# Adjacency max layer, masked eight-head attention and residual layer norms

A Trainium2 kernel in Tile, and a series of changes to it. Each change is traced through the code, then its result is given.

The kernel handles 128 batches in 32 groups of four: an adjacency matmul with row max and layer norm, then masked eight-head attention, output projection and two more norms. The q, k and v projections of a group, and its output projection except in the last two groups, are 2 x 2 block products with seven multiplications (`p1` to `p7`), using operand sums from `left_sums` and weight differences from `weight_sums`. TensorE does matmuls and transposes into eight PSUM banks, ScalarE copies, exponentials and normalisations, VectorE sums, maxima and statistics, and GpSimd small scalars and some adds. The work is a list of events sorted by (slot, step), closed by a hand-ordered `tail` for the last batches. A final loop ties each instruction to the one before it on its engine, so each engine keeps code order, while tile slots and data dependences order the engines against each other.

## The reference

~~~python
import numpy as np
import jax
import jax.numpy as jnp
def _softmax(x, axis=-1):
    return jax.nn.softmax(x, axis=axis)
def _gelu(x):
    return jax.nn.gelu(x, approximate=True)
def _silu(x):
    return jax.nn.silu(x)
def _sigmoid(x):
    return jax.nn.sigmoid(x)
def _layernorm(x, axis=-1, eps=1e-5):
    m = jnp.mean(x, axis=axis, keepdims=True)
    v = jnp.var(x, axis=axis, keepdims=True)
    return (x - m) / jnp.sqrt(v + eps)
def _scatter_add(tgt, idx, src, axis=0):
    return tgt.at[idx].add(src)
def _segment_sum(src, seg, n):
    return jax.ops.segment_sum(src, seg, n)
kernel_name = 'mk_adj_resnorm_d2_adj_512_871908'
def setup_inputs(seed: int = 0):
    np.random.seed(seed)
    _w = jnp.asarray
    def _rec_inputs():
        import jax
        import jax.numpy as jnp
        _gk = jax.random.key(seed)
        x = -0.001547 + 1.001 * jax.random.normal(jax.random.fold_in(_gk, 1), (128, 128, 512), jnp.float32)
        _a = jax.random.bernoulli(jax.random.fold_in(_gk, 2), 0.0625, (128, 128))
        _a = jnp.logical_or(_a, jnp.swapaxes(_a, -1, -2))
        _a = jnp.logical_or(_a, jnp.eye(128, dtype=bool))
        _af = _a.astype(jnp.float32)
        _af = _af * jax.random.uniform(jax.random.fold_in(_gk, 3), (128, 128), jnp.float32, 0.05, 0.237401)
        adj = _af
        return x, adj
    x, adj = _rec_inputs()
    def _L0_gnn_setup():
        import jax, jax.numpy as jnp
        import numpy as np
        key = jax.random.key(seed)
        k1, k2, k3, k4 = jax.random.split(key, 4)
        B, D, N = (4, 128, 512)
        scale = 1.0 / np.sqrt(2 * D)
        x = jax.random.normal(k1, (B, D, N), dtype=jnp.float32)
        W1 = jax.random.normal(k2, (D, D), dtype=jnp.float32) * scale
        W2 = jax.random.normal(k3, (D, D), dtype=jnp.float32) * scale
        b = jax.random.normal(k4, (D,), dtype=jnp.float32) * scale
        return {'x': x, 'W1': W1, 'W2': W2, 'b': b}
    _L0_gnn_all = _L0_gnn_setup()
    _L0_gnn_in = {k: v for k, v in _L0_gnn_all.items() if k in ('b', )}
    del _L0_gnn_all
    def _L1_gnn_setup():
        import jax, jax.numpy as jnp
        import numpy as np
        B, N, D, H = (16, 1025, 512, 8)
        LN_EPS = 1e-05
        def _make_mask(key, n):
            n_proto = n - 1
            adj = jax.random.bernoulli(key, 0.03, (n_proto, n_proto)).astype(jnp.float32)
            adj = jnp.clip(adj + adj.T + jnp.eye(n_proto, dtype=jnp.float32), 0.0, 1.0)
            mask = jnp.zeros((n, n), dtype=jnp.float32)
            mask = mask.at[0, :].set(1.0).at[:, 0].set(1.0)
            mask = mask.at[1:, 1:].set(adj)
            return mask
        key = jax.random.key(seed)
        ks = jax.random.split(key, 7)
        s = 1.0 / np.sqrt(D)
        return {'x': jax.random.normal(ks[0], (B, N, D), dtype=jnp.float32), 'w_qkv': jax.random.uniform(ks[1], (D, 3 * D), dtype=jnp.float32, minval=-s, maxval=s), 'w_proj': jax.random.uniform(ks[2], (D, D), dtype=jnp.float32, minval=-s, maxval=s), 'b_proj': jnp.zeros((D,), dtype=jnp.float32), 'ln_gamma': jnp.ones((D,), dtype=jnp.float32), 'ln_beta': jnp.zeros((D,), dtype=jnp.float32), 'attn_mask': _make_mask(ks[3], N)}
    _L1_gnn_all = _L1_gnn_setup()
    _L1_gnn_in = {k: v for k, v in _L1_gnn_all.items() if k in ('w_qkv', 'w_proj', 'b_proj', 'ln_gamma', 'ln_beta', )}
    del _L1_gnn_all
    return {
        "x": x,
        "adj": adj,
        "L0_gnn_b": _L0_gnn_in["b"],
        "L1_gnn_w_qkv": _L1_gnn_in["w_qkv"],
        "L1_gnn_w_proj": _L1_gnn_in["w_proj"],
        "L1_gnn_b_proj": _L1_gnn_in["b_proj"],
        "L1_gnn_ln_gamma": _L1_gnn_in["ln_gamma"],
        "L1_gnn_ln_beta": _L1_gnn_in["ln_beta"],
    }
def reference(x, adj, L0_gnn_b, L1_gnn_w_qkv, L1_gnn_w_proj, L1_gnn_b_proj, L1_gnn_ln_gamma, L1_gnn_ln_beta):
    import jax
    import jax.numpy as jnp
    def _L0_gnn_ref(x, W1, W2, b):
        import jax, jax.numpy as jnp
        import numpy as np
        A = jnp.einsum('od,bdn->bon', W1, x)
        C = jnp.einsum('od,bdn->bon', W2, x) + b[None, :, None]
        pre = A[:, :, None, :] + (C - A)[:, :, :, None]
        out = jnp.max(jax.nn.relu(pre), axis=-1)
        return out
    def _L1_gnn_ref(x, w_qkv, w_proj, b_proj, ln_gamma, ln_beta, attn_mask):
        import jax, jax.numpy as jnp
        import numpy as np
        B, N, D, H = (16, 1025, 512, 8)
        LN_EPS = 1e-05
        def _make_mask(key, n):
            n_proto = n - 1
            adj = jax.random.bernoulli(key, 0.03, (n_proto, n_proto)).astype(jnp.float32)
            adj = jnp.clip(adj + adj.T + jnp.eye(n_proto, dtype=jnp.float32), 0.0, 1.0)
            mask = jnp.zeros((n, n), dtype=jnp.float32)
            mask = mask.at[0, :].set(1.0).at[:, 0].set(1.0)
            mask = mask.at[1:, 1:].set(adj)
            return mask
        b, n, d = x.shape
        hd = d // H
        scale = hd ** (-0.5)
        qkv = (x @ w_qkv).reshape(b, n, 3, H, hd).transpose(2, 0, 3, 1, 4)
        q, k, v = (qkv[0], qkv[1], qkv[2])
        attn = jnp.einsum('bhnd,bhmd->bhnm', q, k) * scale
        attn = jnp.where(attn_mask[None, None] == 0, -jnp.inf, attn)
        attn = jax.nn.softmax(attn, axis=-1)
        o = jnp.einsum('bhnm,bhmd->bhnd', attn, v).transpose(0, 2, 1, 3).reshape(b, n, d)
        o = o @ w_proj + b_proj
        mu = jnp.mean(o, axis=-1, keepdims=True)
        var = jnp.mean(jnp.square(o - mu), axis=-1, keepdims=True)
        ln = (o - mu) * jax.lax.rsqrt(var + LN_EPS) * ln_gamma + ln_beta
        return o + ln
    x = _layernorm(x + _L0_gnn_ref(x, adj, adj, L0_gnn_b), axis=-1)
    x = _layernorm(x + _L1_gnn_ref(x, L1_gnn_w_qkv, L1_gnn_w_proj, L1_gnn_b_proj, L1_gnn_ln_gamma, L1_gnn_ln_beta, adj), axis=-1)
    return x
~~~

## The kernel

This version passes the check below.

~~~python
from contextlib import ExitStack
import concourse.bass as bass
import concourse.tile as tile
from concourse import mybir
from concourse.masks import make_identity
from concourse._compat import with_exitstack
FP = mybir.dt.float32
AF = mybir.ActivationFunctionType
ALU = mybir.AluOpType
AX = mybir.AxisListType
H = 8
EPS = 1e-5
MASKED = -1e30
ORDER = ("p1", "p7", "p5", "p6", "p2", "p4", "p3")
B11, T1, B21, B22, T2, T3, T4, KEPT = range(8)
B12 = {"q": T1, "k": T1, "v": T1, "o": KEPT}
RIGHT = {"p1": B11, "p2": B21, "p3": B22, "p4": T4, "p5": T1, "p6": T2, "p7": T3}
BANK = {"p1": "a", "p2": "a", "p7": "c", "p4": "c", "p5": "d", "p3": "d", "p6": "b"}
@with_exitstack
def tile_adj_resnorm_d2(
    ctx: ExitStack,
    tc: tile.TileContext,
    x: bass.AP,
    adj: bass.AP,
    b0: bass.AP,
    w_qkv: bass.AP,
    w_proj: bass.AP,
    b_proj: bass.AP,
    ln_gamma: bass.AP,
    ln_beta: bass.AP,
    out: bass.AP,
):
    nc = tc.nc
    B, T, D = x.shape
    P = 128
    G = 4
    assert T == P and D == 512 and B % G == 0
    NG = B // G
    KC = D // P
    HD = D // H
    HP = H // 2
    scale = HD ** -0.5
    HT = 2 * P
    const = ctx.enter_context(tc.tile_pool(name="const", bufs=1))
    xpool = ctx.enter_context(tc.tile_pool(name="xpool", bufs=17))
    half = ctx.enter_context(tc.tile_pool(name="half", bufs=3))
    work = ctx.enter_context(tc.tile_pool(name="work", bufs=1))
    small = ctx.enter_context(tc.tile_pool(name="small", bufs=6))
    ps_b = ctx.enter_context(tc.tile_pool(name="ps_b", bufs=1, space=bass.MemoryType.PSUM))
    ps_2 = ctx.enter_context(tc.tile_pool(name="ps_2", bufs=1, space=bass.MemoryType.PSUM))
    ps_1 = ctx.enter_context(tc.tile_pool(name="ps_1", bufs=2, space=bass.MemoryType.PSUM))
    xt = {}
    def load_x(b):
        xt[b] = xpool.tile([P, D], FP, tag="xt", name=f"xt_{b}")
        nc.sync.dma_start(xt[b], x[b])
    adj_sb = const.tile([P, P], FP, name="adj_sb")
    b0_sb = const.tile([P, 1], FP, name="b0_sb")
    ident = const.tile([P, P], FP, name="ident")
    make_identity(nc, ident)
    mhalf = const.tile([P, 1], FP, name="mhalf")
    nc.vector.memset(mhalf, -0.5)
    W = {}
    def load_w(name, src):
        w = const.tile([P, 8 if name == "o" else 7, 2, HT], FP, name=f"w_{name}")
        W[name] = w
        s = src.rearrange("(h c p) (d f) -> h p d c f", p=P, c=2, d=2)
        for h in range(2):
            for d in range(2):
                nc.sync.dma_start(w[:, B12[name] if (h, d) == (0, 1) else 2 * h + d], s[h, :, d])
    def weight_sums(name, engines, first=0):
        w, b12 = W[name], B12[name]
        todo = [(T3, B22, b12), (T1, b12, B11), (T2, B22, T1), (T4, B21, T2)]
        for e, (o, i0, i1) in zip(engines, todo[first:]):
            e.tensor_tensor(w[:, o], w[:, i0], w[:, i1], op=ALU.subtract)
    def load_row(vec, name):
        t = const.tile([P, D], FP, name=name)
        nc.sync.dma_start(t, bass.AP(tensor=vec.tensor, offset=vec.offset, ap=[[0, P], [1, D]]))
        return t
    wsrc = {n: w_qkv[:, i * D : (i + 1) * D] for i, n in enumerate(("q", "k", "v"))}
    wsrc["o"] = w_proj
    nc.sync.dma_start(adj_sb, adj)
    load_x(0)
    load_x(1)
    nc.sync.dma_start(b0_sb, b0.rearrange("(p o) -> p o", o=1))
    for b in range(2, G + 2):
        load_x(b)
    load_w("q", wsrc["q"])
    load_w("k", wsrc["k"])
    beta_sb = load_row(ln_beta, "beta_sb")
    load_w("v", wsrc["v"])
    load_x(G + 2)
    load_x(G + 3)
    load_w("o", wsrc["o"])
    bproj_sb = load_row(b_proj, "bproj_sb")
    gamma_sb = load_row(ln_gamma, "gamma_sb")
    adjT_ps = ps_1.tile([P, P], FP, tag="ps1", name="adjT_ps")
    nc.tensor.transpose(adjT_ps, adj_sb, ident)
    adjT = const.tile([P, P], FP, name="adjT")
    nc.scalar.copy(adjT, adjT_ps)
    mask = const.tile([P, P], FP, name="mask")
    mask_b = mask[:, None, :].to_broadcast([P, H, P])
    def stats(src, name):
        st = small.tile([P, 6], FP, tag="bnst", name=f"st_{name}")
        nc.vector.bn_stats(st, src)
        mv = small.tile([P, 2], FP, tag="mv", name=f"mv_{name}", bufs=8)
        nc.vector.bn_aggr(mv, st)
        return mv
    def rstd_of(mv, name):
        r = small.tile([P, 1], FP, tag="rstd", name=f"rstd_{name}", bufs=8)
        nc.gpsimd.tensor_scalar(r, mv[:, 1:2], EPS, None, op0=ALU.add)
        nc.gpsimd.tensor_tensor(r, r, mhalf, op=ALU.pow)
        return r
    norm0 = {}
    pa0 = {}
    def layer0_conv(b, ps=None):
        pa0[b] = ps_1.tile([P, D], FP, tag="ps1", name=f"pa_{b}") if ps is None else ps
        nc.tensor.matmul(pa0[b], adjT, xt[b], start=True, stop=True)
    def layer0_stats(b):
        mv = stats(xt[b], f"0_{b}")
        norm0[b] = mv, rstd_of(mv, f"0_{b}")
    def layer0_shift(b, eng=None):
        eng = eng or nc.gpsimd
        mv, rstd = norm0[b]
        r = small.tile([P, 1], FP, tag="r", name=f"r_{b}")
        nc.vector.tensor_reduce(r, pa0.pop(b), AX.X, ALU.max)
        eng.tensor_scalar(r, r, b0_sb, 0.0, op0=ALU.add, op1=ALU.max)
        m = small.tile([P, 1], FP, tag="m", name=f"m_{b}")
        eng.tensor_tensor(m, mv[:, 0:1], r, op=ALU.add)
        sh = small.tile([P, 1], FP, tag="sh", name=f"sh_{b}")
        eng.tensor_scalar(sh, r, m, rstd, op0=ALU.subtract, op1=ALU.mult)
        norm0[b] = rstd, sh
    def layer0_norm(b):
        rstd, sh = norm0.pop(b)
        nc.scalar.activation(xt[b], xt[b], AF.Identity, bias=sh, scale=rstd)
    xT = {}
    def transpose_x(b):
        h, j = b // 2, b % 2
        if h not in xT:
            xT[h] = half.tile([P, KC, HT], FP, tag="xT", name=f"xT_{h}")
        pt = ps_1.tile([P, KC, P], FP, tag="ps1", name=f"ptx_{b}")
        for c in range(KC):
            nc.tensor.transpose(pt[:, c, :], xt[b][:, c * P : (c + 1) * P], ident)
        nc.scalar.copy(xT[h][:, :, j * P : (j + 1) * P], pt)
    def add_beta(b):
        nc.gpsimd.tensor_tensor(xt[b], xt[b], beta_sb, op=ALU.add)
    lefts = {}
    def left_blocks(key, h0, h1):
        lefts[key] = {"p1": h0[:, 0:2, :], "p2": h0[:, 2:4, :], "a21": h1[:, 0:2, :], "p4": h1[:, 2:4, :]}
    def left_sums(key, eng=None):
        s = lefts[key]
        eng = eng or nc.vector
        def make(p, tag, i0, i1, op, bufs=1):
            s[p] = work.tile([P, 2, HT], FP, tag=tag, name=f"{tag}_{key[0]}{key[1]}", bufs=bufs)
            eng.tensor_tensor(s[p], s[i0], s[i1], op=op)
        make("p7", "s3", "p1", "a21", ALU.subtract)
        make("p5", "s1", "a21", "p4", ALU.add)
        make("p6", "s2", "p5", "p1", ALU.subtract)
        make("p3", "s4", "p2", "p6", ALU.subtract, bufs=2)
    class Block:
        def __init__(self, name, w, left, transposed, dst):
            self.name, self.w, self.left, self.transposed = name, W[w], left, transposed
            self.dst = dst
            self.bank, self.t = {}, {}
        def tmp(self, n):
            self.t[n] = work.tile([P, 2, HT], FP, tag=f"b{n}", name=f"b{n}_{self.name}")
            return self.t[n]
        def multiply(self, p):
            bank, first = BANK[p], BANK[p] not in self.bank
            if first:
                self.bank[bank] = ps_b.tile([P, 2, HT], FP, tag=f"bank_{bank}", name=f"ps{bank}_{self.name}")
            ps, a, w = self.bank[bank], self.left[p], self.w[:, RIGHT[p]]
            for c in range(2):
                cs = slice(c * P, (c + 1) * P)
                for kc in range(2):
                    lhsT, rhs = (w[:, kc, cs], a[:, kc, :]) if self.transposed else (a[:, kc, cs], w[:, kc, :])
                    nc.tensor.matmul(
                        ps[:, c, :], lhsT, rhs, start=(first and c == 0 and kc == 0),
                        stop=(c == 1 and kc == 1), skip_group_check=True,
                    )
        def step(self, p):
            self.multiply(p)
            bank, t = self.bank, self.t
            add = lambda o, i0, i1: nc.vector.tensor_tensor(o, i0, i1, op=ALU.add)
            if p == "p1":
                nc.scalar.copy(self.tmp("t1"), bank["a"])
            elif p == "p7":
                nc.scalar.copy(self.tmp("t7"), bank["c"])
            elif p == "p5":
                add(self.tmp("t57"), bank["d"], t["t7"])
            elif p == "p6":
                add(self.tmp("u2"), bank["b"], t["t1"])
                add(self.dst(1, 1), t["t57"], t["u2"])
            elif p == "p2":
                nc.scalar.copy(self.dst(0, 0), bank["a"])
            elif p == "p4":
                add(self.dst(1, 0), bank["c"], t["u2"])
            elif p == "p3":
                add(self.dst(0, 1), bank["d"], t["u2"])
    qT, kT, vv, oT, oo = {}, {}, {}, {}, {}
    def qk_block(name, store, g):
        for h in (2 * g, 2 * g + 1):
            store[h] = half.tile([P, KC, HT], FP, tag="qkv", name=f"{name}T_{h}", bufs=8)
        dst = lambda t, d: store[2 * g + t][:, 2 * d : 2 * d + 2, :]
        return Block(f"{name}{g}", name, lefts["x", g], True, dst)
    def row_block(name, w, store, left, g, tag, bufs):
        for h in (2 * g, 2 * g + 1):
            store[h] = half.tile([P, 2, D], FP, tag=tag, name=f"{name}_{h}", bufs=bufs)
        dst = lambda t, d: store[2 * g + t][:, :, d * HT : (d + 1) * HT]
        return Block(f"{name}{g}", w, left, False, dst)
    E = {}
    def scores(b):
        h, j = b // 2, b % 2
        ts = slice(j * P, (j + 1) * P)
        psc = ps_2.tile([P, 2, HP, P], FP, tag="ps2", name=f"psc_{b}")
        for hp in range(HP):
            for s in range(2):
                rs = slice(s * HD, (s + 1) * HD)
                nc.tensor.matmul(psc[:, s, hp, :], qT[h][rs, hp, ts], kT[h][rs, hp, ts], start=True, stop=True)
        e = work.tile([P, H, P], FP, tag="e", name=f"e_{b}", bufs=2)
        nc.vector.scalar_tensor_tensor(
            e, psc.rearrange("p s a m -> p (s a) m"), scale, mask_b, op0=ALU.mult, op1=ALU.add,
        )
        nmax = small.tile([P, H], FP, tag="nmax", name=f"nmax_{b}", bufs=2)
        nc.vector.tensor_reduce(nmax, e, AX.X, ALU.max, negate=True)
        E[b] = e, nmax
    def exps(b):
        e, nmax = E[b]
        sums = small.tile([P, H], FP, tag="sums", name=f"sums_{b}", bufs=2)
        for j in range(H):
            nc.scalar.activation(
                e[:, j, :], e[:, j, :], AF.Exp, bias=nmax[:, j : j + 1], accum_out=sums[:, j : j + 1],
            )
        E[b] = e, sums
    def normalize(b):
        e, sums = E[b]
        rsum = small.tile([P, H], FP, tag="rsum", name=f"rsum_{b}", bufs=2)
        nc.vector.reciprocal(rsum, sums)
        nc.vector.tensor_tensor(e, e, rsum[:, :, None].to_broadcast([P, H, P]), op=ALU.mult)
    eT = {}
    def transpose_e(b):
        e, _ = E.pop(b)
        ppt = ps_2.tile([P, H, P], FP, tag="ps2", name=f"ppt_{b}")
        for j in range(H):
            nc.tensor.transpose(ppt[:, j, :], e[:, j, :], ident)
        eT[b] = work.tile([P, H, P], FP, tag="eT", name=f"eT_{b}", bufs=2)
        nc.scalar.copy(eT[b], ppt)
    def attend(b):
        h, j = b // 2, b % 2
        if j == 0:
            oT[h] = half.tile([P, KC, HT], FP, tag="oT", name=f"oT_{h}")
        et = eT.pop(b)
        pav = ps_1.tile([P, HP, P], FP, tag="ps1", name=f"pav_{b}")
        for hp in range(HP):
            for s in range(2):
                hd = 2 * hp + s
                nc.tensor.matmul(
                    pav[s * HD : (s + 1) * HD, hp, :], vv[h][:, j, hd * HD : (hd + 1) * HD],
                    et[:, s * HP + hp, :], start=True, stop=True,
                )
        nc.scalar.copy(oT[h][:, :, j * P : (j + 1) * P], pav)
    F, PO = {}, {}
    on_pool = lambda b: B - 2 * G <= b < B - 1
    def end1(b):
        o = oo[b // 2][:, b % 2, :]
        nc.vector.tensor_tensor(o, PO.pop(b, o), bproj_sb, op=ALU.add)
        if on_pool(b):
            nc.gpsimd.tensor_tensor(xt[b], o, xt[b], op=ALU.add)
        mv = stats(o, f"1_{b}")
        F[b] = mv, rstd_of(mv, f"1_{b}")
    def end2(b):
        o = oo[b // 2][:, b % 2, :]
        mv, rstd = F[b]
        t = work.tile([P, D], FP, tag="t", name=f"t_{b}", bufs=2)
        y = xt[b]
        nc.vector.scalar_tensor_tensor(t, o, mv[:, 0:1], gamma_sb, op0=ALU.subtract, op1=ALU.mult)
        if not on_pool(b):
            nc.vector.tensor_tensor(y, o, y, op=ALU.add)
        nc.vector.scalar_tensor_tensor(y, t, rstd, y, op0=ALU.mult, op1=ALU.add)
        mv2 = stats(y, f"2_{b}")
        rstd2 = rstd_of(mv2, f"2_{b}")
        sh = small.tile([P, 1], FP, tag="sh2", name=f"sh2_{b}")
        nc.gpsimd.tensor_scalar(sh, mv2[:, 0:1], rstd2, -1.0, op0=ALU.mult, op1=ALU.mult)
        F[b] = rstd2, sh
    def end3(b):
        rstd2, sh = F.pop(b)
        y = xt.pop(b)
        nc.scalar.activation(y, y, AF.Identity, bias=sh, scale=rstd2)
        nc.sync.dma_start(out[b], y)
    def plain_o(b):
        h, j = b // 2, b % 2
        if h not in oo:
            oo[h] = half.tile([P, 2, D], FP, tag="o", name=f"o_{h}")
        po = ps_b.tile([P, D], FP, tag=f"bank_{'acdb'[b % 4]}", name=f"po_{b}")
        for d in range(2):
            for kc in range(KC):
                w = W["o"][:, ((B11, KEPT), (B21, B22))[kc // 2][d], kc % 2]
                nc.tensor.matmul(
                    po[:, d * HT : (d + 1) * HT], oT[h][:, kc, j * P : (j + 1) * P], w,
                    start=(d == 0 and kc == 0), stop=(d == 1 and kc == KC - 1), skip_group_check=True,
                )
        PO[b] = po
    events = []
    def at(i, k, f, *a):
        events.append(((i, k), len(events), f, a))
    def x_sums(g):
        left_blocks(("x", g), xT[2 * g], xT[2 * g + 1])
        left_sums(("x", g))
    def o_sums(g):
        left_blocks(("o", g), oT[2 * g], oT[2 * g + 1])
        left_sums(("o", g))
    def block_at(make, places):
        box = []
        at(places[0][0], places[0][1] - 0.5, lambda: box.append(make()))
        for i, k, p in places:
            at(i, k, lambda p=p: box[0].step(p))
    in_slot = lambda i, order=ORDER: [(i, k, p) for k, p in enumerate(order)]
    first_tail = B - G
    for b in range(B):
        g, j = b // G, b % G
        if b < first_tail:
            at(b, 1.1, scores, b)
            at(b, 2.1, exps, b)
            at(b, 5.1, normalize, b)
        if b + 1 < first_tail:
            at(b + 1, 3.1 if b else -0.1, transpose_e, b)
            at(b + 1, 5.2, attend, b)
        elif b + 1 == first_tail:
            at(b, 6.6, transpose_e, b)
        if g >= 1:
            pre = G * (g - 2) + 2 + j
            if b >= 2 * G:
                at(pre - 2, 6.1, load_x, b)
            if b >= G + 2:
                at(pre - 1, 2.2, layer0_conv, b)
                at(pre - 1, 2.3, layer0_stats, b)
                at(pre - 1, 2.4, layer0_shift, b)
            at(pre, 0.1 if b > G else 2.5, layer0_norm, b)
            at(pre, 4.1, transpose_x, b)
            at(pre, 5.3, add_beta, b)
        post = G * (g + 1) + 2 + j
        if g < NG - 3:
            at(post, 0.2, end1, b)
            at(post, 3.2, end2, b)
            at(post, 6.2, end3, b)
        elif g == NG - 3 and j < G - 1:
            post = G * (g + 1) + 2 + j // 2
            at(post, 0.2 + j % 2 * 3, end1, b)
            at(post, 2.2 + j % 2 * 3, end2, b)
            at(post + j % 2, 4.2 - j % 2 * 4, end3, b)
    v_block = lambda g: row_block("v", "v", vv, lefts["x", g], g, "qkv", 8)
    o_block = lambda g: row_block("o", "o", oo, lefts["o", g], g, "o", 3)
    for g in range(NG):
        if g >= 1:
            at(G * (g - 1) + 1, 6.3, x_sums, g)
        order = ORDER if g else ("p1", "p2", "p7", "p5", "p6", "p4", "p3")
        block_at(lambda g=g: qk_block("q", qT, g), in_slot(G * (g - 1) + 2, order))
        block_at(lambda g=g: qk_block("k", kT, g), in_slot(G * (g - 1) + 3))
        places = in_slot(G * g)
        if g == 0:
            places = [(i // 7, i % 7, p) for i, p in zip((0, 2, 4, 6, 7, 9, 11), ORDER)]
        if g < NG - 1:
            block_at(lambda g=g: v_block(g), places)
        if g < NG - 2:
            at(G * (g + 1), 6.3, o_sums, g)
            block_at(lambda g=g: o_block(g), in_slot(G * (g + 1) + 1))
    def tail():
        a, b, c, d = range(B - 4, B)
        s, t, u, w = range(B - 8, B - 4)
        plain_o(s); end1(s - 1); attend(w); end1(s); scores(a); exps(a); plain_o(t); end2(s - 1)
        normalize(a); scores(b); end3(s - 1); exps(b); end1(t); end2(s); plain_o(u); transpose_e(a)
        normalize(b); end3(s); end1(u); end2(t); plain_o(w); end1(w)
        v = v_block(NG - 1)
        v.step("p1"); v.step("p7"); transpose_e(b); end3(t); v.step("p5"); end2(u)
        scores(c); exps(c); v.step("p6"); end3(u); v.step("p2"); v.step("p4")
        v.step("p3"); normalize(c); scores(d); end2(w)
        attend(a); attend(b); exps(d); end3(w); plain_o(a); transpose_e(c); end1(a)
        normalize(d); plain_o(b); end2(a); transpose_e(d); end1(b)
        attend(c); attend(d); end3(a); end2(b); plain_o(c); end3(b); end1(c); end2(c)
        plain_o(d); end1(d); end3(c); end2(d); end3(d)
    at(first_tail, 0.5, tail)
    V, GP = nc.vector, nc.gpsimd
    for b, bank in enumerate("abcd"):
        layer0_conv(b, ps_b.tile([P, D], FP, tag=f"bank_{bank}", name=f"pa_{b}"))
    start_ps = ps_2.tile([P, 2, D], FP, tag="ps2", name="start_ps")
    for b in range(3):
        layer0_stats(b)
    layer0_shift(0, V)
    layer0_norm(0)
    transpose_x(0)
    layer0_conv(G, start_ps[:, 0])
    layer0_shift(1, V)
    layer0_norm(1)
    transpose_x(1)
    layer0_conv(G + 1, start_ps[:, 1])
    layer0_stats(3)
    layer0_shift(2, V)
    layer0_norm(2)
    layer0_shift(3, V)
    layer0_norm(3)
    weight_sums("q", [GP, GP, V, V])
    layer0_stats(G)
    layer0_shift(G)
    weight_sums("k", [GP, GP, GP, GP])
    V.tensor_scalar(mask, adj_sb, 0.0, MASKED, op0=ALU.is_equal, op1=ALU.mult)
    xT[1] = half.tile([P, KC, HT], FP, tag="xT", name="xT_1")
    left_blocks(("x", 0), xT[0], xT[1])
    at(-2, 0.1, transpose_x, 2)
    at(-2, 0.2, transpose_x, 3)
    at(-2, 0.3, left_sums, ("x", 0))
    at(-2, 3.3, lambda: [add_beta(b) for b in range(G)])
    at(-2, 2.3, layer0_stats, G + 1)
    at(-2, 2.4, layer0_shift, G + 1)
    at(-1, 3.5, weight_sums, "v", [GP, GP, GP, GP])
    at(0, 4.5, weight_sums, "o", [GP, GP, GP, GP])
    for _, _, f, a in sorted(events, key=lambda e: e[:2]):
        f(*a)
    last = {}
    for i in list(nc.cur_bb.bb.instructions):
        if i.engine in last:
            tc.add_manual_dep(
                i, last[i.engine],
                mybir.DependencyInfo(mybir.DependencyClass.NoSync, mybir.DependencyReason.DATA),
                reason="order",
            )
        last[i.engine] = i.name
_INS = [
    "x", "adj", "L0_gnn_b", "L1_gnn_w_qkv", "L1_gnn_w_proj", "L1_gnn_b_proj",
    "L1_gnn_ln_gamma", "L1_gnn_ln_beta",
]
def kernel(**inputs):
    import numpy as _np
    import concourse.bacc as _bacc
    import concourse.tile as _tile
    from concourse.bass_utils import run_bass_kernel_spmd as _run
    nc = _bacc.Bacc("TRN2", target_bir_lowering=False, num_devices=1)
    arrays, args = {}, []
    for name in _INS:
        a = _np.ascontiguousarray(inputs[name])
        arrays[f"in_{name}_dram"] = a
        args.append(nc.dram_tensor(f"in_{name}_dram", a.shape, mybir.dt.from_np(a.dtype), kind="ExternalInput").ap())
    args.append(nc.dram_tensor("out_dram", inputs["x"].shape, FP, kind="ExternalOutput").ap())
    with _tile.TileContext(nc) as tc:
        tile_adj_resnorm_d2(tc, *args)
    r = _run(nc, [arrays], core_ids=[0])
    return r.results[0]["out_dram"]
~~~

## The check

Each version is built for the chip and then run in the instruction-level simulator with its race detector on. The run must end, and the outputs must be finite and agree with the reference within bounds. A version can fail by a data race (a PSUM bank conflict among them), a semaphore race, a deadlock, NaN or inf, wrong values, a read of memory that it has not written, or a refusal by the build. The simulator fills memory that was never written with NaN and refuses most reads of bytes that still belong to an earlier tile. Tile gives a tile its slot at its first write; tiles of one tag take their slots in the order in which the code first writes them, while other ready work may be reordered; a deadlock over slots is found when the kernel is built.

## Change 1, to the kernel above

~~~diff
--- before.py
+++ after.py
@@ -259,12 +259,9 @@
                 )
         nc.scalar.copy(oT[h][:, :, j * P : (j + 1) * P], pav)
     F, PO = {}, {}
-    on_pool = lambda b: B - 2 * G <= b < B - 1
     def end1(b):
         o = oo[b // 2][:, b % 2, :]
         nc.vector.tensor_tensor(o, PO.pop(b, o), bproj_sb, op=ALU.add)
-        if on_pool(b):
-            nc.gpsimd.tensor_tensor(xt[b], o, xt[b], op=ALU.add)
         mv = stats(o, f"1_{b}")
         F[b] = mv, rstd_of(mv, f"1_{b}")
     def end2(b):
@@ -273,8 +270,7 @@
         t = work.tile([P, D], FP, tag="t", name=f"t_{b}", bufs=2)
         y = xt[b]
         nc.vector.scalar_tensor_tensor(t, o, mv[:, 0:1], gamma_sb, op0=ALU.subtract, op1=ALU.mult)
-        if not on_pool(b):
-            nc.vector.tensor_tensor(y, o, y, op=ALU.add)
+        (nc.gpsimd if b >= B - 2 * G else nc.vector).tensor_tensor(y, o, y, op=ALU.add)
         nc.vector.scalar_tensor_tensor(y, t, rstd, y, op0=ALU.mult, op1=ALU.add)
         mv2 = stats(y, f"2_{b}")
         rstd2 = rstd_of(mv2, f"2_{b}")
@@ -290,7 +286,7 @@
         h, j = b // 2, b % 2
         if h not in oo:
             oo[h] = half.tile([P, 2, D], FP, tag="o", name=f"o_{h}")
-        po = ps_b.tile([P, D], FP, tag=f"bank_{'acdb'[b % 4]}", name=f"po_{b}")
+        po = ps_b.tile([P, D], FP, tag=f"bank_{'abcd'[b % 4]}", name=f"po_{b}")
         for d in range(2):
             for kc in range(KC):
                 w = W["o"][:, ((B11, KEPT), (B21, B22))[kc // 2][d], kc % 2]
@@ -322,19 +318,21 @@
             at(b, 2.1, exps, b)
             at(b, 5.1, normalize, b)
         if b + 1 < first_tail:
-            at(b + 1, 3.1 if b else -0.1, transpose_e, b)
+            at(b + 1, 3.1, transpose_e, b)
             at(b + 1, 5.2, attend, b)
         elif b + 1 == first_tail:
-            at(b, 6.6, transpose_e, b)
+            at(b, 5.6, transpose_e, b)
+            at(b, 6.6, attend, b)
         if g >= 1:
             pre = G * (g - 2) + 2 + j
             if b >= 2 * G:
                 at(pre - 2, 6.1, load_x, b)
             if b >= G + 2:
                 at(pre - 1, 2.2, layer0_conv, b)
-                at(pre - 1, 2.3, layer0_stats, b)
-                at(pre - 1, 2.4, layer0_shift, b)
-            at(pre, 0.1 if b > G else 2.5, layer0_norm, b)
+            early = b == G
+            at(pre - 1 + early, 2.3, layer0_stats, b)
+            at(pre - 1 + early, 2.4, layer0_shift, b)
+            at(pre, 0.1 + 3 * early, layer0_norm, b)
             at(pre, 4.1, transpose_x, b)
             at(pre, 5.3, add_beta, b)
         post = G * (g + 1) + 2 + j
@@ -342,11 +340,11 @@
             at(post, 0.2, end1, b)
             at(post, 3.2, end2, b)
             at(post, 6.2, end3, b)
-        elif g == NG - 3 and j < G - 1:
+        elif g == NG - 3:
             post = G * (g + 1) + 2 + j // 2
             at(post, 0.2 + j % 2 * 3, end1, b)
             at(post, 2.2 + j % 2 * 3, end2, b)
-            at(post + j % 2, 4.2 - j % 2 * 4, end3, b)
+            at(post, 4.2 + j % 2 * 2, end3, b)
     v_block = lambda g: row_block("v", "v", vv, lefts["x", g], g, "qkv", 8)
     o_block = lambda g: row_block("o", "o", oo, lefts["o", g], g, "o", 3)
     for g in range(NG):
@@ -366,18 +364,20 @@
     def tail():
         a, b, c, d = range(B - 4, B)
         s, t, u, w = range(B - 8, B - 4)
-        plain_o(s); end1(s - 1); attend(w); end1(s); scores(a); exps(a); plain_o(t); end2(s - 1)
-        normalize(a); scores(b); end3(s - 1); exps(b); end1(t); end2(s); plain_o(u); transpose_e(a)
-        normalize(b); end3(s); end1(u); end2(t); plain_o(w); end1(w)
+        o_sums(NG - 2)
+        o = o_block(NG - 2)
+        o.step("p1"); o.step("p7"); scores(a); exps(a); o.step("p5"); o.step("p6"); normalize(a)
+        scores(b); o.step("p2"); exps(b); o.step("p4"); transpose_e(a); o.step("p3")
+        left_sums(("x", NG - 1), nc.gpsimd)
         v = v_block(NG - 1)
-        v.step("p1"); v.step("p7"); transpose_e(b); end3(t); v.step("p5"); end2(u)
-        scores(c); exps(c); v.step("p6"); end3(u); v.step("p2"); v.step("p4")
-        v.step("p3"); normalize(c); scores(d); end2(w)
-        attend(a); attend(b); exps(d); end3(w); plain_o(a); transpose_e(c); end1(a)
-        normalize(d); plain_o(b); end2(a); transpose_e(d); end1(b)
-        attend(c); attend(d); end3(a); end2(b); plain_o(c); end3(b); end1(c); end2(c)
+        v.step("p1"); normalize(b); end1(s); v.step("p7"); transpose_e(b); end2(s); v.step("p5")
+        scores(c); exps(c); end1(t); v.step("p6"); end3(s); v.step("p2"); v.step("p4"); normalize(c)
+        scores(d); end2(t); v.step("p3"); end1(u)
+        attend(a); attend(b); exps(d); end3(t); end2(u); plain_o(a); transpose_e(c); end1(a); end1(w)
+        normalize(d); end3(u); end2(w); transpose_e(d); plain_o(b); end1(b); end2(a)
+        attend(c); attend(d); end3(w); end2(b); plain_o(c); end3(a); end1(c); end2(c); end3(b)
         plain_o(d); end1(d); end3(c); end2(d); end3(d)
-    at(first_tail, 0.5, tail)
+    at(first_tail, 0, tail)
     V, GP = nc.vector, nc.gpsimd
     for b, bank in enumerate("abcd"):
         layer0_conv(b, ps_b.tile([P, D], FP, tag=f"bank_{bank}", name=f"pa_{b}"))
@@ -398,9 +398,6 @@
     layer0_shift(3, V)
     layer0_norm(3)
     weight_sums("q", [GP, GP, V, V])
-    layer0_stats(G)
-    layer0_shift(G)
-    weight_sums("k", [GP, GP, GP, GP])
     V.tensor_scalar(mask, adj_sb, 0.0, MASKED, op0=ALU.is_equal, op1=ALU.mult)
     xT[1] = half.tile([P, KC, HT], FP, tag="xT", name="xT_1")
     left_blocks(("x", 0), xT[0], xT[1])
@@ -408,8 +405,7 @@
     at(-2, 0.2, transpose_x, 3)
     at(-2, 0.3, left_sums, ("x", 0))
     at(-2, 3.3, lambda: [add_beta(b) for b in range(G)])
-    at(-2, 2.3, layer0_stats, G + 1)
-    at(-2, 2.4, layer0_shift, G + 1)
+    at(-2, 3.5, weight_sums, "k", [GP, GP, GP, GP])
     at(-1, 3.5, weight_sums, "v", [GP, GP, GP, GP])
     at(0, 4.5, weight_sums, "o", [GP, GP, GP, GP])
     for _, _, f, a in sorted(events, key=lambda e: e[:2]):
~~~

The change runs the last-but-one group's output projection as a seven-product block inside `tail`, recomputes the last group's `left_sums` on GpSimd, and moves several startup and closing steps. Two things are to be checked: whether the v block of group `NG - 1` multiplies the recomputed `s1` to `s4` tiles, and whether a slot of tag `o` is free at each first write, `end1(c)` included.

`left_sums` takes `s = lefts[key]` and stores each tile with `s[p] = work.tile(...)`. `v_block(NG - 1)` hands that same dictionary to `Block`, and `multiply` looks up `self.left[p]` at each step. The call `left_sums(("x", NG - 1), nc.gpsimd)` stands before `v.step("p1")`, so `p7`, `p5`, `p6` and `p3` read the new tiles. Tags `s1`, `s2` and `s3` have one slot each: the k block of slot 123 ends group 31's first tiles, the o block's own are read by `o.step("p7")`, `o.step("p5")` and `o.step("p6")`, and then the new ones are written. Their inputs `xT[62]` and `xT[63]` are the last halves in three slots.

Tag `o` has three slots. `oo[58]` and `oo[59]` have their last reads in `end2` at (122, 5.2) and (123, 5.2). In `tail`, `o.step("p6")` first writes `oo[61]`, `o.step("p2")` writes `oo[60]`, and `end1(a)` puts `oo[62]` in the third. `oo[60]` serves `s` and `t`, and `end2(t)` stands before `end1(c)`, so `oo[63]` finds that slot free. Each wait points back in code order.

Verdict: it passes the check.

Result: the version passed the check.

## Change 2, on top of change 1

~~~diff
--- before.py
+++ after.py
@@ -146,12 +146,11 @@
     lefts = {}
     def left_blocks(key, h0, h1):
         lefts[key] = {"p1": h0[:, 0:2, :], "p2": h0[:, 2:4, :], "a21": h1[:, 0:2, :], "p4": h1[:, 2:4, :]}
-    def left_sums(key, eng=None):
+    def left_sums(key):
         s = lefts[key]
-        eng = eng or nc.vector
         def make(p, tag, i0, i1, op, bufs=1):
             s[p] = work.tile([P, 2, HT], FP, tag=tag, name=f"{tag}_{key[0]}{key[1]}", bufs=bufs)
-            eng.tensor_tensor(s[p], s[i0], s[i1], op=op)
+            nc.vector.tensor_tensor(s[p], s[i0], s[i1], op=op)
         make("p7", "s3", "p1", "a21", ALU.subtract)
         make("p5", "s1", "a21", "p4", ALU.add)
         make("p6", "s2", "p5", "p1", ALU.subtract)
@@ -242,7 +241,7 @@
         ppt = ps_2.tile([P, H, P], FP, tag="ps2", name=f"ppt_{b}")
         for j in range(H):
             nc.tensor.transpose(ppt[:, j, :], e[:, j, :], ident)
-        eT[b] = work.tile([P, H, P], FP, tag="eT", name=f"eT_{b}", bufs=2)
+        eT[b] = work.tile([P, H, P], FP, tag="eT", name=f"eT_{b}")
         nc.scalar.copy(eT[b], ppt)
     def attend(b):
         h, j = b // 2, b % 2
@@ -270,7 +269,7 @@
         t = work.tile([P, D], FP, tag="t", name=f"t_{b}", bufs=2)
         y = xt[b]
         nc.vector.scalar_tensor_tensor(t, o, mv[:, 0:1], gamma_sb, op0=ALU.subtract, op1=ALU.mult)
-        (nc.gpsimd if b >= B - 2 * G else nc.vector).tensor_tensor(y, o, y, op=ALU.add)
+        nc.vector.tensor_tensor(y, o, y, op=ALU.add)
         nc.vector.scalar_tensor_tensor(y, t, rstd, y, op0=ALU.mult, op1=ALU.add)
         mv2 = stats(y, f"2_{b}")
         rstd2 = rstd_of(mv2, f"2_{b}")
@@ -286,7 +285,7 @@
         h, j = b // 2, b % 2
         if h not in oo:
             oo[h] = half.tile([P, 2, D], FP, tag="o", name=f"o_{h}")
-        po = ps_b.tile([P, D], FP, tag=f"bank_{'abcd'[b % 4]}", name=f"po_{b}")
+        po = ps_1.tile([P, D], FP, tag="ps1", name=f"po_{b}")
         for d in range(2):
             for kc in range(KC):
                 w = W["o"][:, ((B11, KEPT), (B21, B22))[kc // 2][d], kc % 2]
@@ -320,9 +319,6 @@
         if b + 1 < first_tail:
             at(b + 1, 3.1, transpose_e, b)
             at(b + 1, 5.2, attend, b)
-        elif b + 1 == first_tail:
-            at(b, 5.6, transpose_e, b)
-            at(b, 6.6, attend, b)
         if g >= 1:
             pre = G * (g - 2) + 2 + j
             if b >= 2 * G:
@@ -336,15 +332,10 @@
             at(pre, 4.1, transpose_x, b)
             at(pre, 5.3, add_beta, b)
         post = G * (g + 1) + 2 + j
-        if g < NG - 3:
+        if post < first_tail:
             at(post, 0.2, end1, b)
             at(post, 3.2, end2, b)
             at(post, 6.2, end3, b)
-        elif g == NG - 3:
-            post = G * (g + 1) + 2 + j // 2
-            at(post, 0.2 + j % 2 * 3, end1, b)
-            at(post, 2.2 + j % 2 * 3, end2, b)
-            at(post, 4.2 + j % 2 * 2, end3, b)
     v_block = lambda g: row_block("v", "v", vv, lefts["x", g], g, "qkv", 8)
     o_block = lambda g: row_block("o", "o", oo, lefts["o", g], g, "o", 3)
     for g in range(NG):
@@ -364,19 +355,18 @@
     def tail():
         a, b, c, d = range(B - 4, B)
         s, t, u, w = range(B - 8, B - 4)
-        o_sums(NG - 2)
+        v = v_block(NG - 1)
+        v.step("p1"); end1(s - 2); v.step("p7"); scores(a); exps(a); v.step("p5")
+        v.step("p6"); end2(s - 2); transpose_e(w); v.step("p2"); normalize(a); attend(w)
+        end1(s - 1); v.step("p4"); v.step("p3"); o_sums(NG - 2); end3(s - 2)
         o = o_block(NG - 2)
-        o.step("p1"); o.step("p7"); scores(a); exps(a); o.step("p5"); o.step("p6"); normalize(a)
-        scores(b); o.step("p2"); exps(b); o.step("p4"); transpose_e(a); o.step("p3")
-        left_sums(("x", NG - 1), nc.gpsimd)
-        v = v_block(NG - 1)
-        v.step("p1"); normalize(b); end1(s); v.step("p7"); transpose_e(b); end2(s); v.step("p5")
-        scores(c); exps(c); end1(t); v.step("p6"); end3(s); v.step("p2"); v.step("p4"); normalize(c)
-        scores(d); end2(t); v.step("p3"); end1(u)
-        attend(a); attend(b); exps(d); end3(t); end2(u); plain_o(a); transpose_e(c); end1(a); end1(w)
-        normalize(d); end3(u); end2(w); transpose_e(d); plain_o(b); end1(b); end2(a)
-        attend(c); attend(d); end3(w); end2(b); plain_o(c); end3(a); end1(c); end2(c); end3(b)
-        plain_o(d); end1(d); end3(c); end2(d); end3(d)
+        transpose_e(a); o.step("p1"); scores(b); exps(b); end2(s - 1); attend(a)
+        o.step("p7"); plain_o(a); o.step("p5"); normalize(b); transpose_e(b); end3(s - 1)
+        end1(a); o.step("p6"); scores(c); exps(c); attend(b); end2(a); o.step("p2"); o.step("p4")
+        normalize(c); plain_o(b); transpose_e(c); end3(a); o.step("p3"); end1(b); scores(d); exps(d)
+        attend(c); end1(s); end2(b); plain_o(c); end2(s); normalize(d); end3(b); end1(c)
+        transpose_e(d); end3(s); end1(t); end2(c); attend(d); end3(c); end2(t); end1(u); end3(t)
+        plain_o(d); end2(u); end1(w); end3(u); end1(d); end2(w); end3(w); end2(d); end3(d)
     at(first_tail, 0, tail)
     V, GP = nc.vector, nc.gpsimd
     for b, bank in enumerate("abcd"):
~~~

The change gives `eT` one buffer, moves `plain_o` to tag `ps1`, and rewrites `tail` so that the last v block runs before `o_sums(NG - 2)` and its o block. Two things are to be checked: whether each `attend` is written before the next `transpose_e` fills `eT`, and whether one of the three `o` slots has had its last read before `end1(c)` first writes `oo[c // 2]`.

In the loop `transpose_e` of batch b stands at (b + 1, 3.1) and its `attend` at (b + 1, 5.2), ahead of the next fill at (b + 2, 3.1). `tail` goes on with `transpose_e(w)`, `attend(w)`, `transpose_e(a)`, `attend(a)`, `transpose_e(b)`, `attend(b)`, and then the same pair for `c` and for `d`. The one slot of `eT` is therefore read by matmuls that stand earlier than each copy that refills it.

Tag `o` has three slots. `oo[58]` ends with `end2` of batch 117 at (123, 3.2), and `oo[59]`, for batches 118 and 119, ends with `end2(s - 1)`. After that `end1(a)` first writes `oo[62]`, `o.step("p6")` writes `oo[61]` and `o.step("p2")` writes `oo[60]`, which fills all three. `oo[62]` serves `a` and `b` only; its last reader `end2(b)` precedes `end1(c)`, so `oo[63]` takes that slot. The single slots of `s1`, `s2` and `s3` also pass on in order, because `v.step("p3")` stands before `o_sums(NG - 2)`.

Verdict: it passes the check.

Result: the version passed the check.

## Change 3, on top of change 1

~~~diff
--- before.py
+++ after.py
@@ -270,7 +270,7 @@
         t = work.tile([P, D], FP, tag="t", name=f"t_{b}", bufs=2)
         y = xt[b]
         nc.vector.scalar_tensor_tensor(t, o, mv[:, 0:1], gamma_sb, op0=ALU.subtract, op1=ALU.mult)
-        (nc.gpsimd if b >= B - 2 * G else nc.vector).tensor_tensor(y, o, y, op=ALU.add)
+        (nc.gpsimd if B - 2 * G <= b < B - 2 else nc.vector).tensor_tensor(y, o, y, op=ALU.add)
         nc.vector.scalar_tensor_tensor(y, t, rstd, y, op0=ALU.mult, op1=ALU.add)
         mv2 = stats(y, f"2_{b}")
         rstd2 = rstd_of(mv2, f"2_{b}")
@@ -372,9 +372,9 @@
         v = v_block(NG - 1)
         v.step("p1"); normalize(b); end1(s); v.step("p7"); transpose_e(b); end2(s); v.step("p5")
         scores(c); exps(c); end1(t); v.step("p6"); end3(s); v.step("p2"); v.step("p4"); normalize(c)
-        scores(d); end2(t); v.step("p3"); end1(u)
-        attend(a); attend(b); exps(d); end3(t); end2(u); plain_o(a); transpose_e(c); end1(a); end1(w)
-        normalize(d); end3(u); end2(w); transpose_e(d); plain_o(b); end1(b); end2(a)
+        v.step("p3"); scores(d); end2(t); end1(u)
+        attend(a); attend(b); exps(d); end3(t); end2(u); plain_o(a); transpose_e(c); end1(w); end1(a)
+        normalize(d); end3(u); end2(w); transpose_e(d); plain_o(b); end2(a); end1(b)
         attend(c); attend(d); end3(w); end2(b); plain_o(c); end3(a); end1(c); end2(c); end3(b)
         plain_o(d); end1(d); end3(c); end2(d); end3(d)
     at(first_tail, 0, tail)
~~~

The change moves the residual add of the last two batches from GpSimd to VectorE and, in `tail`, swaps the order of `v.step("p3")`, `scores(d)` and some `end1` and `end2` calls. Two things are to be checked: whether each `end2` still follows its own batch's `end1`, and whether the slots of tags `o` and `e` are free at the first writes in the new order.

In the new `tail`, `end1(s)` and `end2(s)` share the `v.step("p1")` line. `end1(t)` stands on the `scores(c)` line, `end2(t)` and then `end1(u)` follow `scores(d)`, and `end2(u)` comes after `attend(b)`. `end1(w)` and `end1(a)` close that line; `end2(w)`, `end2(a)` and `end1(b)` come in the next one, `end2(b)` in the one after. `end1(c); end2(c)` and `end1(d)` before `end2(d)` complete the eight pairs. For 126 and 127 the add into `y` is now on VectorE, between two VectorE instructions of the same `end2`, in code order.

Tag `o` has three slots: `o.step("p6")` takes one for `oo[61]`, `o.step("p2")` one for `oo[60]`, and `end1(a)` the third for `oo[62]`. `oo[60]` belongs to `s` and `t`, so `end2(t)`, beside `scores(d)`, frees it long before `end1(c)` writes `oo[63]`. Tag `e` has two slots: `transpose_e(a)` stands before `scores(c)`, and `transpose_e(b)` before `scores(d)`. Each first write finds its slot released by earlier code.

Verdict: it passes the check.

Result: the version passed the check.

## Change 4, on top of change 2

~~~diff
--- before.py
+++ after.py
@@ -66,11 +66,11 @@
         s = src.rearrange("(h c p) (d f) -> h p d c f", p=P, c=2, d=2)
         for h in range(2):
             for d in range(2):
-                nc.sync.dma_start(w[:, B12[name] if (h, d) == (0, 1) else 2 * h + d], s[h, :, d])
-    def weight_sums(name, engines, first=0):
-        w, b12 = W[name], B12[name]
-        todo = [(T3, B22, b12), (T1, b12, B11), (T2, B22, T1), (T4, B21, T2)]
-        for e, (o, i0, i1) in zip(engines, todo[first:]):
+                nc.sync.dma_start(w[:, 2 * h + d], s[h, :, d])
+    def weight_sums(name, engines):
+        w = W[name]
+        todo = [(T3, B22, T1), (T1, T1, B11), (T2, B22, T1), (T4, B21, T2)]
+        for e, (o, i0, i1) in zip(engines, todo):
             e.tensor_tensor(w[:, o], w[:, i0], w[:, i1], op=ALU.subtract)
     def load_row(vec, name):
         t = const.tile([P, D], FP, name=name)
@@ -82,14 +82,16 @@
     load_x(0)
     load_x(1)
     nc.sync.dma_start(b0_sb, b0.rearrange("(p o) -> p o", o=1))
-    for b in range(2, G + 2):
-        load_x(b)
     load_w("q", wsrc["q"])
+    load_x(2)
+    load_x(3)
     load_w("k", wsrc["k"])
+    load_x(4)
     beta_sb = load_row(ln_beta, "beta_sb")
+    load_x(5)
     load_w("v", wsrc["v"])
-    load_x(G + 2)
-    load_x(G + 3)
+    load_x(6)
+    load_x(7)
     load_w("o", wsrc["o"])
     bproj_sb = load_row(b_proj, "bproj_sb")
     gamma_sb = load_row(ln_gamma, "gamma_sb")
@@ -267,10 +269,10 @@
         o = oo[b // 2][:, b % 2, :]
         mv, rstd = F[b]
         t = work.tile([P, D], FP, tag="t", name=f"t_{b}", bufs=2)
+        nc.vector.scalar_tensor_tensor(t, o, mv[:, 0:1], gamma_sb, op0=ALU.subtract, op1=ALU.mult)
+        nc.vector.scalar_tensor_tensor(t, t, rstd, o, op0=ALU.mult, op1=ALU.add)
         y = xt[b]
-        nc.vector.scalar_tensor_tensor(t, o, mv[:, 0:1], gamma_sb, op0=ALU.subtract, op1=ALU.mult)
-        nc.vector.tensor_tensor(y, o, y, op=ALU.add)
-        nc.vector.scalar_tensor_tensor(y, t, rstd, y, op0=ALU.mult, op1=ALU.add)
+        nc.vector.tensor_tensor(y, t, y, op=ALU.add)
         mv2 = stats(y, f"2_{b}")
         rstd2 = rstd_of(mv2, f"2_{b}")
         sh = small.tile([P, 1], FP, tag="sh2", name=f"sh2_{b}")
@@ -309,16 +311,13 @@
         for i, k, p in places:
             at(i, k, lambda p=p: box[0].step(p))
     in_slot = lambda i, order=ORDER: [(i, k, p) for k, p in enumerate(order)]
-    first_tail = B - G
     for b in range(B):
         g, j = b // G, b % G
-        if b < first_tail:
-            at(b, 1.1, scores, b)
-            at(b, 2.1, exps, b)
-            at(b, 5.1, normalize, b)
-        if b + 1 < first_tail:
-            at(b + 1, 3.1, transpose_e, b)
-            at(b + 1, 5.2, attend, b)
+        at(b, 1.1, scores, b)
+        at(b, 2.1, exps, b)
+        at(b, 5.1, normalize, b)
+        at(b + 1, 3.1, transpose_e, b)
+        at(b + 1, 5.2, attend, b)
         if g >= 1:
             pre = G * (g - 2) + 2 + j
             if b >= 2 * G:
@@ -331,13 +330,13 @@
             at(pre, 0.1 + 3 * early, layer0_norm, b)
             at(pre, 4.1, transpose_x, b)
             at(pre, 5.3, add_beta, b)
-        post = G * (g + 1) + 2 + j
-        if post < first_tail:
-            at(post, 0.2, end1, b)
-            at(post, 3.2, end2, b)
-            at(post, 6.2, end3, b)
-    v_block = lambda g: row_block("v", "v", vv, lefts["x", g], g, "qkv", 8)
-    o_block = lambda g: row_block("o", "o", oo, lefts["o", g], g, "o", 3)
+        n = 7 * (G * (g + 1) + 2 + j)
+        if g == NG - 2:
+            n = 7 * (B - 2) + 5 + 4 * j
+        if g < NG - 1:
+            at(n // 7, n % 7 + 0.2, end1, b)
+            at((n + 3) // 7, (n + 3) % 7 + 0.2, end2, b)
+            at((n + 6) // 7, (n + 6) % 7 + 0.2, end3, b)
     for g in range(NG):
         if g >= 1:
             at(G * (g - 1) + 1, 6.3, x_sums, g)
@@ -347,44 +346,37 @@
         places = in_slot(G * g)
         if g == 0:
             places = [(i // 7, i % 7, p) for i, p in zip((0, 2, 4, 6, 7, 9, 11), ORDER)]
+        block_at(lambda g=g: row_block("v", "v", vv, lefts["x", g], g, "qkv", 8), places)
         if g < NG - 1:
-            block_at(lambda g=g: v_block(g), places)
-        if g < NG - 2:
             at(G * (g + 1), 6.3, o_sums, g)
-            block_at(lambda g=g: o_block(g), in_slot(G * (g + 1) + 1))
-    def tail():
-        a, b, c, d = range(B - 4, B)
-        s, t, u, w = range(B - 8, B - 4)
-        v = v_block(NG - 1)
-        v.step("p1"); end1(s - 2); v.step("p7"); scores(a); exps(a); v.step("p5")
-        v.step("p6"); end2(s - 2); transpose_e(w); v.step("p2"); normalize(a); attend(w)
-        end1(s - 1); v.step("p4"); v.step("p3"); o_sums(NG - 2); end3(s - 2)
-        o = o_block(NG - 2)
-        transpose_e(a); o.step("p1"); scores(b); exps(b); end2(s - 1); attend(a)
-        o.step("p7"); plain_o(a); o.step("p5"); normalize(b); transpose_e(b); end3(s - 1)
-        end1(a); o.step("p6"); scores(c); exps(c); attend(b); end2(a); o.step("p2"); o.step("p4")
-        normalize(c); plain_o(b); transpose_e(c); end3(a); o.step("p3"); end1(b); scores(d); exps(d)
-        attend(c); end1(s); end2(b); plain_o(c); end2(s); normalize(d); end3(b); end1(c)
-        transpose_e(d); end3(s); end1(t); end2(c); attend(d); end3(c); end2(t); end1(u); end3(t)
-        plain_o(d); end2(u); end1(w); end3(u); end1(d); end2(w); end3(w); end2(d); end3(d)
-    at(first_tail, 0, tail)
+            i = G * (g + 1) + 1
+            places = in_slot(i)
+            if g == NG - 2:
+                places = [(i + n // 7, n % 7, p) for n, p in zip((0, 2, 4, 6, 7, 9, 11), ORDER)]
+            block_at(lambda g=g: row_block("o", "o", oo, lefts["o", g], g, "o", 3), places)
+    for j in range(G):
+        b = B - G + j
+        at(b + 1, 6.4, plain_o, b)
+        at(b + 1, 6.5, end1, b)
+        at(b + 2, 0.6, end2, b)
+        at(b + 2, 3.6, end3, b)
     V, GP = nc.vector, nc.gpsimd
     for b, bank in enumerate("abcd"):
         layer0_conv(b, ps_b.tile([P, D], FP, tag=f"bank_{bank}", name=f"pa_{b}"))
     start_ps = ps_2.tile([P, 2, D], FP, tag="ps2", name="start_ps")
+    for j in range(2):
+        layer0_conv(G + j, start_ps[:, j])
     for b in range(3):
         layer0_stats(b)
     layer0_shift(0, V)
     layer0_norm(0)
-    transpose_x(0)
-    layer0_conv(G, start_ps[:, 0])
     layer0_shift(1, V)
     layer0_norm(1)
-    transpose_x(1)
-    layer0_conv(G + 1, start_ps[:, 1])
+    transpose_x(0)
     layer0_stats(3)
     layer0_shift(2, V)
     layer0_norm(2)
+    transpose_x(1)
     layer0_shift(3, V)
     layer0_norm(3)
     weight_sums("q", [GP, GP, V, V])
~~~

The change loads every weight's block (0, 1) into `T1`, replaces `tail` with scheduled events, and reorders startup loads, convolutions and the arithmetic of `end2`. Two things are to be checked: whether every block of `W["o"]` that `plain_o` reads, `KEPT` among them, has been written with the weight it stands for, and whether tag `o`'s three slots suffice where `plain_o` and the last o block interleave.

`load_w` now writes `w[:, 2 * h + d]`, which for h and d in 0 and 1 means blocks 0 to 3: `B11`, `T1`, `B21`, `B22`. `weight_sums` writes `T3`, `T1`, `T2` and `T4`, that is 5, 1, 4 and 6. Together they cover blocks 0 to 6 of `W["o"]`, which is allocated with eight. `plain_o` takes `((B11, KEPT), (B21, B22))[kc // 2][d]`; with `d` = 1 and `kc` = 0 that is `KEPT`, block 7. Block (0, 1) went to `T1`, where it was then replaced by its difference with `B11`.

Tag `o` has three slots. `oo[59]` ends with `end2` of batch 119 at (125, 3.2). `oo[61]` is first written at (125, 6), `oo[62]` by `end1` at (125, 6.5), `oo[60]` at (126, 0). `oo[62]` ends at (127, 0.6), before `oo[63]` starts at (127, 6.5), so three suffice.

The schedule therefore reaches `plain_o` of batch 124 at (125, 6.4). Its fifth matmul streams block 7 of `W["o"]`, bytes never written.

Verdict: it reads memory that it has not written, or goes out of bounds.

Result: the version read memory that it had not written, or went out of bounds.

~~~text
RuntimeError: Attempt to read data for sbuf tensor w_o_123 (id: 22) accessed memory that's uninitialized
~~~
